# A change to a kernel

A Trainium2 kernel in raw Bass. Each change is traced through the code before it is run; then its result is given, and at the end why.

## The inputs

From the reference program:

~~~python
kernel_name = 'mk_sandwich_d1_jaxref_r4_866f90'
~~~

The reference program's inputs, by name, type and shape:

~~~text
L0_attn_hidden_states: float32 [8, 512, 512]
L0_attn_q_w: float32 [512, 512]
L0_attn_q_b: float32 [512]
L0_attn_k_w: float32 [32, 512]
L0_attn_k_b: float32 [32]
L0_attn_v_w: float32 [32, 512]
L0_attn_v_b: float32 [32]
L0_attn_o_w: float32 [512, 512]
L0_attn_o_b: float32 [512]
L0_ffn_router_weight: float32 [8, 512]
L0_ffn_gate_up_proj: float32 [8, 704, 512]
L0_ffn_down_proj: float32 [8, 512, 352]
L0_ffn_sh_gate_w: float32 [1408, 512]
L0_ffn_sh_up_w: float32 [1408, 512]
L0_ffn_sh_down_w: float32 [512, 1408]
L0_ffn_shared_gate_w: float32 [1, 512]
~~~

## The kernel

This version passes the check below. Parts that the changes do not touch are left out, as marked.

~~~python
import concourse.bass as bass
from concourse import mybir
from contextlib import ExitStack
F32 = mybir.dt.float32
F32R = mybir.dt.float32r
BF16 = mybir.dt.bfloat16
I32 = mybir.dt.int32
U32 = mybir.dt.uint32
ALU = mybir.AluOpType
ACT = mybir.ActivationFunctionType
AX_X = mybir.AxisListType.X
P = 128
S = 512
NB = 8
D = 512
C = D // P
QT = S // P
# ... lines 18 to 21 left out
R = E + 1
# ... lines 23 to 27 left out
TS = 512
# ... lines 29 to 35 left out
def line_of(shape, dt):
    size = 2 if dt == BF16 else 4
    for n in shape[1:]:
        size *= n
    return LINE if size % LINE == 0 else 32
class Steps:
    def __init__(self, engine, sem):
        self.engine, self.sem, self.n = engine, sem, 0
    def then_wait(self, instruction):
        instruction.then_inc(self.sem, 1)
        self.n += 1
        self.engine.wait_ge(self.sem, self.n)
class InverseStd:
    STEPS = 4 * NEWTON + 1
    def __init__(self, nc, sb, sem, name, constants):
        self.nc, self.constants = nc, constants
        self.stats = sb("stats" + name, [P, QT, 6])
        self.mean_var = sb("mean_var" + name, [P, QT, 2])
        self.half = sb("half" + name, [P, QT])
        self.bits = sb("bits" + name, [P, QT])
        self.t = sb("t" + name, [P, 3, QT])
        self.rstd = sb("rstd" + name, [P, QT])
        self.bias = sb("bias" + name, [P, QT])
        self.row_six = sem("row_six" + name)
        self.row_var = sem("row_var" + name)
        self.guessed = sem("guessed" + name)
        self.newton = sem("newton" + name)
        self.ready = sem("std_ready" + name)
# ... lines 64 to 72 left out
    def halve(self, n):
        self.nc.vector.wait_ge(self.row_var, 3 * n + 1)
        self.nc.vector.tensor_scalar(self.half[:], self.mean_var[:, :, 1], EPS, 0.5, ALU.add,
                                     ALU.mult).then_inc(self.row_var, 1)
    def shift_bits(self, n):
        self.nc.vector.wait_ge(self.row_var, 3 * n + 2)
        self.nc.vector.tensor_scalar(self.bits[:].bitcast(I32), self.half[:].bitcast(I32), 1, None,
# ... lines 80 to 84 left out
    def refine(self, n):
# ... lines 86 to 94 left out
        for k in range(NEWTON):
            step(a, y, y, ALU.mult)
            step(b, a, self.half[:], ALU.mult)
            step(a, three_halves, b, ALU.subtract)
            y_next = self.rstd[:] if k == NEWTON - 1 else y
# ... lines 100 to 106 stand in the diff
            return ctx.enter_context(nc.sbuf_tensor("at_" + name, shape, dt, align_bytes=line_of(shape, dt)))
        def sem(name):
            return ctx.enter_context(nc.semaphore("at_" + name))
        wq_s = [sb(f"wq{j}", [P, C, D], F32R) for j in range(2)]
        wvk_s = [sb(f"wvk{j}", [P, C, 2 * HD], F32R) for j in range(2)]
        wo_s = [sb(f"wo{j}", [P, C, D], F32R) for j in range(2)]
        wr_s = [sb(f"wr{j}", [P, C, R], F32R) for j in range(2)]
        qb_s = sb("qb", [P, C])
        vkb_s = sb("vkb", [2 * HD, 1])
        vks_s = sb("vks", [2 * HD, 1])
        vkbs_s = sb("vkbs", [2 * HD, 1])
        ob_s = sb("ob", [P, D])
        x_in = sb("x_in", [P, QT, D])
        x_res = sb("x_res", [P, QT, D])
        y = sb("y", [P, QT, D])
        xn2 = sb("xn2", [P, QT, D])
        xT = [sb(f"xT{j}", [P, C, S], F32R) for j in range(2)]
        vk = sb("vk", [2 * HD, S])
        vk_h = [sb(f"vk_h{j}", [2 * HD, S], F32R) for j in range(2)]
        q_h = [[sb(f"q_h{j}{r}", [P, S], F32R) for j in range(2)] for r in range(2)]
        Qs = sb("Qs", [3 * HD, H, S], F32R)
        Ks = sb("Ks", [3 * HD, S], F32R)
# ... lines 129 to 134 left out
        OT = [sb(f"OT{j}", [P, C, S], F32R) for j in range(2)]
        nmax = sb("nmax", [P, 3, QT])
        over_sum, mixed_f = sb("over_sum", [P, S]), sb("mixed_f", [P, S])
        ones = sb("ones", [P, P], F32R)
        norm = [InverseStd(nc, sb, sem, f"_{of}", norm_constants) for of in ("x", "projection", "x1")]
        lgT = over_sum[0:R, :]
        bank = [ctx.enter_context(nc.psum_tensor(f"at_bank{i}", [P, 512], F32)) for i in range(8)]
# ... lines 142 to 147 left out
        WEIGHTS = [(x_res[:, :, 0:2 * HD], wvk_s, wvk), (y[:], wq_s, wq), (xn2[:], wo_s, wo),
                   (x_res[:, :, 2 * HD:2 * HD + R], wr_s, wr)]
        b_in = sem("b_in")
        x_in_s, x_res_s = sem("x_in_s"), sem("x_res_s")
        q_moved = [sem(f"q_moved{c}") for c in range(C)]
# ... lines 153 to 159 stand in the diff
        rt_ps, lg_ps = sem("rt_ps"), sem("lg_ps")
        vk_high, inverted, mixed_taken = sem("vk_high"), sem("inverted"), sem("mixed_taken")
        max_ready, xT1_lo, xT2_lo, OT_lo = sem("max_ready"), sem("xT1_lo"), sem("xT2_lo"), sem("OT_lo")
        qkv_lo, v_ready, y_ready, lg_ready = sem("qkv_lo"), sem("v_ready"), sem("y_ready"), sem("lg_ready")
# ... lines 164 to 174 left out
        block = ctx.enter_context(nc.Block())
        def turns(engine, turn):
            turn(0, True, False)
            with engine.Fori(1, NB - 1) as b:
                turn(b, False, False)
            turn(NB - 1, False, True)
        def seq(dram, b):
            return dram[bass.ds(b, 1)].rearrange("o p t d -> p (o t) d")
        @block.sync
        def _(sp):
            sp.dma_start(x_in[:], seq(x, 0)).then_inc(x_in_s, 16)
            for part, (staged, _, dram) in enumerate(WEIGHTS[0:2]):
                sp.dma_start(staged, dram).then_inc(w_in[part], 16)
            sp.dma_start(qb_s[:], qb).then_inc(b_in, 16)
            sp.dma_start(vkb_s[:], vkb).then_inc(b_in, 16)
            sp.dma_start(ob_s[:], ob.partition_broadcast(P)).then_inc(b_in, 16)
            for part, (staged, _, dram) in enumerate(WEIGHTS[2:4]):
                sp.dma_start(staged, dram).then_inc(w_in[2 + part], 16)
            def store_x1(n):
                sp.wait_ge(x1_ready, QT * n + QT)
                sp.dma_start(seq(x1_out, n), y[:]).then_inc(x1_stored, 16)
# ... lines 196 to 201 stand in the diff
                    sp.dma_start(Ks[HD * at:HD * at + HD, :].bitcast(F32),
                                 vk_h[half][HD:2 * HD, :].bitcast(F32)).then_inc(k_moved, 16)
                for c in range(C + 1):
                    if c < C:
                        sp.wait_ge(qkv_lo, 5 * n + 2 + c)
                        for half in range(2):
                            sp.dma_start(q_dram[half, c], q_h[c % 2][half][:].bitcast(F32)).then_inc(q_spilled[c], 16)
                    if c > 0:
                        sp.wait_ge(q_spilled[c - 1], 32 * n + 32)
                        for at, half in ((0, 0), (1, 1), (2, 0)):
                            sp.dma_start(Qs[HD * at:HD * at + HD, HG * (c - 1):HG * c, :].bitcast(F32),
                                         q_dram[half, c - 1].rearrange("(g d) t -> d g t", g=HG)
# ... lines 214 to 217 left out
            def turn(b, first, last):
                if not last:
                    sp.wait_ge(xT1_ps, C * b + C)
                    sp.dma_start(x_in[:], seq(x, b + 1)).then_inc(x_in_s, 16)
                if not first:
                    sp.wait_ge(x1_ready, QT * b)
                    sp.dma_start(x_res[:], seq(x, b)).then_inc(x_res_s, 16)
                    store_x1(b - 1)
                if not last:
                    sp.wait_ge(shifted, 3 * H * b + 3 * H)
# ... lines 228 to 237 stand in the diff
            def split_product(out, w, x_, cols, xcols):
                n = 0
                for c in range(C):
# ... lines 241 to 245 left out
            def transpose_x(src, c, out, done):
                for t in range(QT):
                    last = nc.tensor.transpose(out[:, t * P:(t + 1) * P], src[:, t, c * P:(c + 1) * P], idf[:])
                last.then_inc(done, 1)
            def project_qkv(n, u, start=False):
# ... lines 251 to 256 left out
                if u == 0:
                    last = split_product(S_ps[0][0:2 * HD, :], wvk_s, xT, slice(0, 2 * HD), slice(0, S))
                else:
                    last = split_product(UNIT_PS[u][:], wq_s, xT, slice((u - 1) * P, u * P), slice(0, S))
                last.then_inc(qkv_ps, 1)
            def transpose_v(n):
                pe.wait_ge(pt_ready, 3 * H * n)
                pe.wait_ge(qkv_lo, 5 * n + 1)
                for j in range(QT):
                    last = nc.tensor.matmul(T_ps[0][:, j * HD:(j + 1) * HD], vk[0:HD, j * P:(j + 1) * P],
                                            idf[0:HD, 0:HD], start=True, stop=True)
# ... lines 268 to 270 left out
            for c in range(C):
                transpose_x(x_in, c, X_ps[c], xT1_ps)
# ... lines 273 to 279 left out
            def route(n):
                pe.wait_ge(xT2_lo, C * n + C)
                split_product(sum_ps[0:R, :], wr_s, xT, slice(0, R), slice(0, S)).then_inc(rt_ps, 1)
# ... lines 283 to 399 left out
            pe.wait_ge(lg_ready, NB)
# ... lines 401 to 404 left out
        def _(dve):
# ... lines 406 to 414 left out
            def low_x(n, c, ps, hi_sem, lo_sem):
                dve.wait_ge(hi_sem, C * n + c + 1)
                nc.vector.tensor_tensor(xT[1][:, c, :], ps[:], xT[0][:, c, :].bitcast(F32),
                                        ALU.subtract).then_inc(lo_sem, 1)
# ... lines 419 to 459 left out
            def take_projection(n, first):
                if not first:
                    dve.wait_ge(x1_stored, 16 * n)
# ... lines 463 to 559 left out
        def _(act):
# ... lines 561 to 564 left out
            def high_x(n, c, ps, ps_sem, hi_sem):
                act.wait_ge(ps_sem, C * n + c + 1)
                nc.scalar.activation(xT[0][:, c, :], ps[:], ACT.Copy).then_inc(hi_sem, 1)
# ... lines 568 to 589 left out
            for i in range(QT):
                normalize(x_in, x_in, 0, 0, i, x_normed)
            for c in range(C):
                high_x(0, c, X_ps[c], xT1_ps, xT1_hi)
# ... lines 594 to 605 left out
            def turn(b, first, last):
                def exp(h, tb):
                    act.wait_ge(shifted, 3 * H * b + 3 * h + tb + 1)
                    g = h // HG
                    if h % HG == 0 and tb == 0:
                        if g >= 2:
                            act.wait_ge(mixed, C * b + g - 1)
                        elif not first:
                            act.wait_ge(mixed, C * b)
                    nc.scalar.activation(PT[g % 2][:, h % HG, TFROM[tb]:TFROM[tb] + TW[tb]],
                                         T_ps[tb][:, 0:TW[tb]], ACT.Exp).then_inc(pt_ready, 1)
                for s in range(1, H + 1):
# ... lines 618 to 623 stand in the diff
                        high_mixed(b, C - 2)
                    for tb in range(3):
                        exp(s - 1, tb)
                    for i in (0, 1) if s % 2 == 0 else (2, 3):
                        if s in (8, 9) and not first:
                            normalize(y, y, 1, b - 1, i, y_normed)
                        if s in (12, 13) and not last:
                            normalize(x_in, x_in, 0, b + 1, i, x_normed)
# ... lines 632 to 637 left out
                if not first:
                    act.wait_ge(xn2_moved, 16 * b)
                    for i in range(QT):
# ... lines 641 to 646 stand in the diff
            turns(act, turn)
            for i in range(QT):
                normalize(y, y, 1, NB - 1, i, y_normed)
# ... lines 650 to 655 stand in the diff
        @block.gpsimd
        def _(pool):
            def add_residual(n, i):
# ... lines 659 to 661 left out
            def turn(b, first, last):
                for h in range(H):
                    pool.wait_ge(max_ready, 3 * H * b + 3 * h + 3)
                    if h >= 3:
                        pool.wait_ge(shifted, 3 * H * b + 3 * (h - 2))
                    elif not first:
                        pool.wait_ge(shifted, 3 * H * b)
                    nc.gpsimd.tensor_tensor(minus_max[h % 3][:], idf[:].unsqueeze(1).to_broadcast([P, QT, P]),
                                            nmax[:, h % 3, :].unsqueeze(2).to_broadcast([P, QT, P]),
                                            ALU.mult).then_inc(diagonal_ready, 1)
                    if h == 5 and not first:
                        norm[1].refine(b - 1)
                    if h == 8 and not last:
                        norm[0].refine(b + 1)
                    if 8 <= h < 8 + QT and not first:
                        add_residual(b - 1, h - 8)
                if not first:
                    norm[2].refine(b - 1)
            nc.gpsimd.memset(norm_constants[:, 0, :], 0.0)
            nc.gpsimd.memset(norm_constants[:, 1, :], 1.5)
            nc.gpsimd.memset(idf[:], 0.0)
# ... lines 683 to 685 left out
            nc.gpsimd.affine_select(out=idf[:], in_=idf[:], compare_op=ALU.not_equal, fill=1.0, base=0,
# ... lines 687 to 690 left out
            for k in range(2):
                nc.gpsimd.tensor_copy(idb[:, k, :], idf[:])
                nc.gpsimd.tensor_copy(mask[:, k, :], mask_f[:])
            nc.gpsimd.tensor_copy(ones[:], ones_f[:].rearrange("p t d -> p (t d)")).then_inc(made, 1)
            norm[0].refine(0)
            turns(pool, turn)
            norm[1].refine(NB - 1)
            for i in range(QT):
                add_residual(NB - 1, i)
            norm[2].refine(NB - 1)
def build_routing(nc, logits, gate, weight, slot, token_of_slot, tile_expert, weights):
    ctx = ExitStack()
    with ctx:
        def sb(name, shape, dt=F32):
            return ctx.enter_context(nc.sbuf_tensor("ro_" + name, shape, dt, align_bytes=line_of(shape, dt)))
        def sem(name):
            return ctx.enter_context(nc.semaphore("ro_" + name))
# ... lines 708 to 713 left out
        before = sb("before", [P, P], BF16)
# ... lines 715 to 759 left out
        def _(act):
            act.wait_ge(shifted, 1)
            nc.scalar.activation(prob[:], t1[:], ACT.Exp)
            nc.scalar.activation(gate[:], logits[:, :, E], ACT.Exp, scale=-1.0).then_inc(exponentials, 1)
# ... lines 764 to 783 left out
        def _(dve):
# ... lines 785 to 837 left out
            steps.then_wait(nc.vector.tensor_scalar(base[:], base[:], float(TS), None, ALU.mult))
# ... lines 839 to 863 left out
class GatedProducts:
    def __init__(self, nc, pe, rows, xT, act, gate_up_ps, out_ps, sems):
        self.nc, self.pe, self.rows, self.xT, self.act = nc, pe, rows, xT, act
        self.gate_up_ps, self.out_ps, self.s = gate_up_ps, out_ps, sems
        self.NC = len(rows)
    def gate_up(self, n, c, gate_cols, up_cols):
        pe, m = self.pe, self.rows[c]
        if c >= 2:
            pe.wait_ge(self.s["act_ready"], self.NC * n + c - 1)
# ... lines 873 to 879 left out
        last.then_inc(self.s["gate_up_done"], 1)
    def down(self, n, c, weights):
# ... lines 882 to 884 left out
        pe.wait_ge(self.s["act_ready"], self.NC * n + c + 1)
# ... lines 886 to 893 left out
    def transpose_x(self, src, c, idf):
        ps = self.gate_up_ps[1 - c // 2][c % 2]
        for t in range(QT):
            last = self.nc.tensor.transpose(ps[:, t * P:(t + 1) * P], src[:, t, c * P:(c + 1) * P], idf[:])
        last.then_inc(self.s["xT_done"], 1)
def high_x(nc, n, c, xT, gate_up_ps, s):
    nc.scalar.wait_ge(s["xT_done"], C * n + c + 1)
    nc.scalar.activation(xT[0][:, c, :], gate_up_ps[1 - c // 2][c % 2][:], ACT.Copy).then_inc(s["xT_hi"], 1)
def low_x(nc, n, c, xT, gate_up_ps, s):
    nc.vector.wait_ge(s["xT_hi"], C * n + c + 1)
    nc.vector.tensor_tensor(xT[1][:, c, :], gate_up_ps[1 - c // 2][c % 2][:], xT[0][:, c, :].bitcast(F32),
                            ALU.subtract).then_inc(s["xT_lo"], 1)
def gate_silu(nc, n, c, rows, silu, gate_up_ps, s):
    NC, m = len(rows), rows[c]
    nc.scalar.wait_ge(s["gate_up_done"], NC * n + c + 1)
    nc.scalar.wait_ge(s["act_ready"], NC * n + max(c - 1, 0))
    nc.scalar.activation(silu[c % 2][0:m, :], gate_up_ps[c % 2][0][0:m, :], ACT.Silu).then_inc(s["silu_ready"], 1)
def gate_times_up(nc, n, c, rows, silu, act, gate_up_ps, s):
    NC, m = len(rows), rows[c]
    nc.vector.wait_ge(s["silu_ready"], NC * n + c + 1)
    nc.vector.tensor_tensor(silu[c % 2][0:m, :], silu[c % 2][0:m, :], gate_up_ps[c % 2][1][0:m, :],
# ... lines 915 to 922 left out
    nc.vector.tensor_tensor(act[c % 2][1][0:m, :], silu[c % 2][0:m, :], act[c % 2][0][0:m, :].bitcast(F32),
                            ALU.subtract).then_inc(s["act_ready"], 1)
GATED_SEMS = ("xT_done", "xT_hi", "xT_lo", "gate_up_done", "silu_ready", "product", "act_ready", "down_done",
              "out_done", "out_taken")
class ExpertWeights:
    ROWS = [P] * (I_MOE // P) + [I_MOE % P]
    NC = len(ROWS)
    PIECES = [(0, k) for k in range(C)] + [(1, c) for c in range(NC)]
    TURN = [PIECES[0:3], PIECES[3:5], PIECES[5:7]]
    WN = len(PIECES)
    def __init__(self, nc, ctx, gu, dn, tile_expert):
        def sb(name, shape, dt=F32):
            return ctx.enter_context(nc.sbuf_tensor("ex_" + name, shape, dt, align_bytes=line_of(shape, dt)))
        self.nc, self.gu, self.dn, self.tile_expert = nc, gu, dn, tile_expert
        self.whole = [sb("gu_in", [P, C, 2 * I_MOE]), sb("dn_in", [P, self.NC, D])]
        self.gu_s = [[sb(f"gu{r}{j}", [P, C, 2 * I_MOE], F32R) for j in range(2)] for r in range(2)]
        self.dn_s = [[sb(f"dn{r}{j}", [P, self.NC, D], F32R) for j in range(2)] for r in range(2)]
        self.loaded, self.hi, self.lo = [ctx.enter_context(nc.semaphore("ex_w_" + what))
                                         for what in ("loaded", "hi", "lo")]
    def load(self, sp, n):
        e = sp.value_load(self.tile_expert[0:1, bass.ds(n, 1)], min_val=0, max_val=E - 1)
        full, last = (self.NC - 1) * P, self.ROWS[-1]
        gu_in, dn_in = self.whole
        sp.dma_start(gu_in[:], self.gu[bass.ds(e, 1)].rearrange("o p k i -> p (o k) i")).then_inc(self.loaded, 16)
        sp.dma_start(dn_in[:, 0:self.NC - 1, :], self.dn[bass.ds(e, 1), 0:full].rearrange(
            "o (c p) d -> p (o c) d", p=P)).then_inc(self.loaded, 16)
        sp.dma_start(dn_in[0:last, self.NC - 1, :], self.dn[bass.ds(e, 1), full:I_MOE].rearrange(
            "o p d -> (o p) d")).then_inc(self.loaded, 16)
# ... lines 951 to 954 left out
    def split_hi(self, n, r, q):
        self.nc.scalar.wait_ge(self.loaded, 48 * n + 48)
        self.nc.scalar.activation(self.piece(q, r, 0), self.piece(q), ACT.Copy).then_inc(self.hi, 1)
    def split_lo(self, n, r, q):
        self.nc.vector.wait_ge(self.hi, self.WN * n + q + 1)
# ... lines 960 to 977 stand in the diff
        sp.dma_start(t[:, :, P:2 * P], self.shu[:, :, cols]).then_inc(done, 16)
        sp.dma_start(t[:, 0:2, 2 * P:4 * P], self.shd[:, c, :].rearrange("p (a d) -> p a d", a=2)).then_inc(done, 16)
def build_experts(nc, xn, weights, ys, token_of_slot, stored, stage, idf):
    ctx = ExitStack()
    with ctx:
        def sb(name, shape, dt=F32):
            return ctx.enter_context(nc.sbuf_tensor("ex_" + name, shape, dt, align_bytes=line_of(shape, dt)))
        def sem(name):
            return ctx.enter_context(nc.semaphore("ex_" + name))
        rows, NC, WN, TURN = weights.ROWS, weights.NC, weights.WN, weights.TURN
        xg = [sb(f"xg{r}", [P, QT, D]) for r in range(2)]
        index = [sb(f"index{r}", [P, QT], U32) for r in range(2)]
        xT = [sb(f"xT{j}", [P, C, TS], F32R) for j in range(2)]
        silu = [sb(f"silu{r}", [P, TS]) for r in range(2)]
        act_s = [[sb(f"act{r}{j}", [P, TS], F32R) for j in range(2)] for r in range(2)]
        y_out = stage.yk[1]
        bank = [ctx.enter_context(nc.psum_tensor(f"ex_bank{i}", [P, 512], F32)) for i in range(8)]
        gate_up_ps, out_ps = [bank[0:2], bank[2:4]], bank[4:8]
# ... lines 996 to 998 left out
        block = ctx.enter_context(nc.Block())
        def turns(engine, turn):
            with engine.Fori(0, NT // 2) as pair:
                turn(2 * pair, 0, False)
                turn(2 * pair + 1, 1, False)
            turn(NT - 1, 0, True)
        @block.sync
        def _(sp):
            def turn(n, r, last):
                if not last:
# ... lines 1009 to 1015 stand in the diff
                sp.dma_start(ys[bass.ds(n, 1)].rearrange("o p t d -> p (o t) d"), y_out[:]).then_inc(stored, 16)
            turns(sp, turn)
        @block.gpsimd
        def _(pool):
            def gather(n, r, uses):
                nc.gpsimd.tensor_copy(index[r][:], token_of_slot[:, bass.ds(QT * n, QT)]).then_inc(index_ready[r], 1)
                pool.wait_ge(index_ready[r], 1)
                pool.wait_ge(index_ready[r], uses)
                for t in range(QT):
                    pool.indirect_dma_start(out=xg[r][:, t, :], out_offset=None, in_=xn,
                                            in_offset=bass.IndirectOffsetOnAxis(ap=index[r][:, t:t + 1], axis=0)
# ... lines 1027 to 1029 left out
            with pool.Fori(2, NT // 2 + 1) as uses:
                pool.wait_ge(s["xT_done"], 2 * C * uses - 3 * C)
                gather(2 * uses - 2, 0, uses)
                pool.wait_ge(s["xT_done"], 2 * C * uses - 2 * C)
                gather(2 * uses - 1, 1, uses)
            pool.wait_ge(s["xT_done"], C * (NT - 2))
            gather(NT - 1, 0, NT // 2 + 1)
        @block.tensor
        def _(pe):
            g = GatedProducts(nc, pe, rows, xT, act_s, gate_up_ps, out_ps, s)
            pe.wait_ge(gathered[0], 16 * QT)
            for c in range(C):
                g.transpose_x(xg[0], c, idf)
            def turn(n, r, last):
                def gate(c):
                    return lambda j, k: weights.gu_s[r][j][:, k, c * P:c * P + rows[c]]
                def up(c):
                    return lambda j, k: weights.gu_s[r][j][:, k, I_MOE + c * P:I_MOE + c * P + rows[c]]
                pe.wait_ge(s["xT_lo"], C * n + C)
                pe.wait_ge(weights.lo, WN * n + WN)
                for c in range(NC):
                    g.gate_up(n, c, gate(c), up(c))
                    if c == NC - 1 and not last:
                        pe.wait_ge(gathered[1 - r], 16 * QT * ((n - r) // 2 + 1 + r) if isinstance(n, int)
                                   else 8 * QT * (n - r) + 16 * QT * (1 + r))
                        pe.wait_ge(s["act_ready"], NC * n + NC - 1)
                        g.transpose_x(xg[1 - r], 0, idf)
                        g.transpose_x(xg[1 - r], 1, idf)
                    if c > 0:
                        g.down(n, c - 1, lambda k: weights.dn_s[r][k][0:rows[c - 1], c - 1, :])
                if not last:
                    pe.wait_ge(s["act_ready"], NC * n + NC)
                    g.transpose_x(xg[1 - r], 2, idf)
                    g.transpose_x(xg[1 - r], 3, idf)
                g.down(n, NC - 1, lambda k: weights.dn_s[r][k][0:rows[NC - 1], NC - 1, :])
            turns(pe, turn)
        @block.scalar
        def _(act):
            for c in range(C):
                high_x(nc, 0, c, xT, gate_up_ps, s)
            def turn(n, r, last):
                q = 0
                for c in range(NC):
                    gate_silu(nc, n, c, rows, silu, gate_up_ps, s)
                    if not last:
                        for _ in TURN[c]:
                            if q == 0:
                                act.wait_ge(s["out_done"], QT * n)
                            weights.split_hi(n + 1, 1 - r, q)
                            q += 1
                if not last:
                    for c in range(C):
                        high_x(nc, n + 1, c, xT, gate_up_ps, s)
                act.wait_ge(stored, 16 * n)
                for i in range(QT):
                    act.wait_ge(s["out_done"], QT * n + i + 1)
                    nc.scalar.activation(y_out[:, i, :], out_ps[i][:], ACT.Copy).then_inc(s["out_taken"], 1)
            turns(act, turn)
        @block.vector
        def _(dve):
            for q in range(WN):
                weights.split_lo(0, 0, q)
            for c in range(C):
                low_x(nc, 0, c, xT, gate_up_ps, s)
            def turn(n, r, last):
                q = 0
                for c in range(NC):
                    gate_times_up(nc, n, c, rows, silu, act_s, gate_up_ps, s)
                    if not last:
                        for _ in TURN[c]:
                            weights.split_lo(n + 1, 1 - r, q)
                            q += 1
                if not last:
                    for c in range(C):
                        low_x(nc, n + 1, c, xT, gate_up_ps, s)
            turns(dve, turn)
def build_shared(nc, stage, ys, ys_stored, x1, out, gate, weight, slot, idf, norm_constants):
    ctx = ExitStack()
    with ctx:
        def sb(name, shape, dt=F32):
            return ctx.enter_context(nc.sbuf_tensor("sh_" + name, shape, dt, align_bytes=line_of(shape, dt)))
        def sem(name):
            return ctx.enter_context(nc.semaphore("sh_" + name))
        NC = I_SH // P
        rows = [P] * NC
# ... lines 1115 to 1122 stand in the diff
        index = sb("index", [P, 2, QT], U32)
        scales = sb("scales", [P, 3, QT])
        norm = InverseStd(nc, sb, sem, "", norm_constants)
        bank = [ctx.enter_context(nc.psum_tensor(f"sh_bank{i}", [P, 512], F32)) for i in range(8)]
        gate_up_ps, out_ps = [bank[0:2], bank[2:4]], bank[4:8]
        s = {name: sem(name) for name in GATED_SEMS}
        w_hi, w_lo, x1_in, stored = sem("w_hi"), sem("w_lo"), sem("x1_in"), sem("stored")
# ... lines 1130 to 1132 left out
        block = ctx.enter_context(nc.Block())
        def seq(dram, b):
            return dram[bass.ds(b, 1)].rearrange("o p t d -> p (o t) d")
        def turns(engine, turn):
# ... lines 1137 to 1182 stand in the diff
            return [(gate_s[j][:, :, cols], t[:, :, 0:P]), (up_s[j][:, :, cols], t[:, :, P:2 * P]),
                    (dn_s[j][:, c, :].rearrange("p (a d) -> p a d", a=2), t[:, 0:2, 2 * P:4 * P])]
        @block.scalar
        def _(act):
            def split_hi(c):
                act.wait_ge(stage.loaded[c % 2], 48 * (c // 2) + 48)
                for dst, src in pieces(c, 0):
# ... lines 1190 to 1197 stand in the diff
            def normalize(b):
                for i in range(QT):
                    act.wait_ge(norm.ready, b + 1)
                    nc.scalar.activation(f[:, i, :], f[:, i, :], ACT.Identity, bias=norm.bias[:, i:i + 1],
                                         scale=norm.rstd[:, i:i + 1]).then_inc(normed, 1)
            def turn(b, last, begun=0):
                for c in range(begun, NC):
# ... lines 1205 to 1213 stand in the diff
                    act.wait_ge(s["out_done"], QT * b + i + 1)
                    nc.scalar.activation(f[:, i, :], out_ps[i][:], ACT.Copy,
                                         scale=scales[:, 2, i:i + 1]).then_inc(s["out_taken"], 1)
            turn(0, False, NC - 1)
            with act.Fori(1, NB - 1) as b:
                turn(b, False)
            turn(NB - 1, True)
            normalize(NB - 1)
        @block.vector
        def _(dve):
            def split_lo(c):
                dve.wait_ge(w_hi, c + 1)
                for (dst, src), (high, _) in zip(pieces(c, 1), pieces(c, 0)):
# ... lines 1227 to 1234 stand in the diff
            def add_picks(b, i):
                if i > 0:
                    norm.await_stats(b, i)
# ... lines 1238 to 1246 left out
            def first_guess(b):
                norm.await_stats(b)
                nc.vector.memset(norm.half[:], 0.0)
# ... lines 1250 to 1253 left out
            def turn(b, last, begun=0):
                for c in range(begun, NC):
                    gate_times_up(nc, b, c, rows, silu, act_s, gate_up_ps, s)
                    if begun == 0 and c < QT:
# ... lines 1258 to 1266 stand in the diff
            with dve.Fori(1, NB - 1) as b:
                turn(b, False)
            turn(NB - 1, True)
            for i in range(QT):
                add_picks(NB - 1, i)
            first_guess(NB - 1)
        @block.gpsimd
        def _(pool):
            def turn(b, turns_begun):
                nc.gpsimd.tensor_copy(index[:], slot[:, :, bass.ds(QT * b, QT)]).then_inc(index_ready, 1)
                pool.wait_ge(w_lo, NC)
                pool.wait_ge(index_ready, turns_begun)
                for i in range(QT):
                    for k in range(2):
                        pool.indirect_dma_start(out=yk[k][:, i, :], out_offset=None, in_=ys,
                                                in_offset=bass.IndirectOffsetOnAxis(ap=index[:, k, i:i + 1], axis=0)
                                                ).then_inc(gathered[i], 16)
                norm.refine(b)
                for i in range(QT):
                    pool.wait_ge(normed, QT * b + i + 1)
                    pool.wait_ge(x1_in, 16 * b + 16)
                    nc.gpsimd.tensor_tensor(f[:, i, :], f[:, i, :], yk[0][:, i, :], ALU.add).then_inc(finished, 1)
            pool.wait_ge(ys_stored, 16 * NT)
            with pool.Fori(1, NB + 1) as turns_begun:
                turn(turns_begun - 1, turns_begun)
def build_layer(nc, x, wq, wvk, wo, wr, qb, vkb, ob, gu, dn, shg, shu, shd, out):
    def scratch(name, rows):
# ... lines 1294 to 1299 stand in the diff
            return ctx.enter_context(nc.sbuf_tensor(name, shape, dt, align_bytes=line_of(shape, dt)))
# ... lines 1301 to 1307 stand in the diff
        slot = sb("slot", [P, 2, NTT], I32)
# ... lines 1309 to 1315 stand in the diff
            build_experts(nc, xn, weights, ys.rearrange("(n t p) d -> n p t d", t=QT, p=P), token_of_slot,
                          ys_stored, stage, idf)
        build_shared(nc, stage, ys, ys_stored, by_sequence(x1), by_sequence(out), gate, weight, slot, idf,
                     norm_constants)
def kernel(**inputs):
# ... lines 1321 to 1324 left out
    def chunked(w):
        return np.ascontiguousarray(w.T.reshape(-1, P, w.shape[0]).transpose(1, 0, 2))
    arrays = {
        "x_in": a["hidden_states"].reshape(NB * S, D),
# ... lines 1329 to 1342 left out
    args = [nc.dram_tensor(k, v.shape, F32, kind="ExternalInput").ap() for k, v in arrays.items()]
    out = nc.dram_tensor("out", (NB * S, D), F32, kind="ExternalOutput").ap()
    build_layer(nc, *args, out)
    r = run_bass_kernel_spmd(nc, [arrays], core_ids=[0])
    return r.results[0]["out"].reshape(NB, S, D)
~~~

## The check

Each version is built for the chip and then run in the instruction-level simulator with its race detector on. The run must end, and the outputs must be finite and agree with the reference within bounds. A version can fail by a data race, a semaphore race, a deadlock, NaN or inf, wrong values, a read of memory that it has not written, or a refusal by the build. The simulator fills memory that was never written with NaN and refuses most reads of bytes that still belong to an earlier tile.

## Change 1, to the kernel above

~~~diff
--- before.py
+++ after.py
@@ -100,7 +100,7 @@
             step(y_next, y, a, ALU.mult)
         step(b, self.mean_var[:, :, 0], self.rstd[:], ALU.mult)
         self.nc.gpsimd.tensor_tensor(self.bias[:], zero, b, ALU.subtract).then_inc(self.ready, 1)
-def build_attention(nc, x, wq, wvk, wo, wr, qb, vkb, ob, x1_out, xn_out, logits, idf, idb, mask, norm_constants):
+def build_attention(nc, x, wq, wvk, wo, wr, qb, vkb, ob, x1_out, xn_out, xnT_out, logits, idf, idb, mask, norm_constants):
     ctx = ExitStack()
     with ctx:
         def sb(name, shape, dt=F32):
@@ -153,7 +153,7 @@
         q_spilled = [sem(f"q_spilled{c}") for c in range(C)]
         k_moved = sem("k_moved")
         q_dram = nc.dram_tensor("q_dram", (2, C, P, S), F32, kind="Internal").ap()
-        x1_stored = sem("x1_stored")
+        x1_stored, xnT_stored = sem("x1_stored"), sem("xnT_stored")
         scores, shifted, summed, mixed, projected = (sem("scores"), sem("shifted"), sem("summed"), sem("mixed"),
                                                      sem("projected"))
         xT1_ps, qkv_ps, v_ps, xT2_ps = sem("xT1_ps"), sem("qkv_ps"), sem("v_ps"), sem("xT2_ps")
@@ -196,6 +196,11 @@
             def store_xn(n):
                 sp.wait_ge(xn_ready, QT * n + QT)
                 sp.dma_start(seq(xn_out, n), xn2[:]).then_inc(xn2_moved, 16)
+            def store_xnT(n):
+                sp.wait_ge(xT2_lo, C * n + C)
+                for half in range(2):
+                    sp.dma_start(xnT_out[bass.ds(n, 1), half].rearrange("o p c t -> p (o c) t"),
+                                 xT[half][:].bitcast(F32)).then_inc(xnT_stored, 16)
             def move_qkv(n):
                 sp.wait_ge(qkv_lo, 5 * n + 1)
                 for at, half in ((0, 0), (1, 0), (2, 1)):
@@ -228,10 +233,13 @@
                     move_qkv(b + 1)
                 if not first:
                     store_xn(b - 1)
+                    store_xnT(b - 1)
             turns(sp, turn)
             store_x1(NB - 1)
             store_xn(NB - 1)
+            store_xnT(NB - 1)
             sp.wait_ge(x1_stored, 16 * NB)
+            sp.wait_ge(xnT_stored, 32 * NB)
             sp.wait_ge(xn2_moved, 16 * NB + 16)
         @block.tensor
         def _(pe):
@@ -618,6 +626,8 @@
                     if s - 3 in AV_STEP[:C - 2]:
                         high_mixed(b, AV_STEP.index(s - 3), first)
                     if s == H and not last:
+                        if not first:
+                            act.wait_ge(xnT_stored, 32 * (b - 1))
                         for c in range(C):
                             high_x(b + 1, c, X_ps[c], xT1_ps, xT1_hi)
                     if s == H:
@@ -641,6 +651,8 @@
                         normalize(xn2, y, 2, b - 1, i, xn_ready)
                 high_mixed(b, C - 1)
                 if not first:
+                    if last:
+                        act.wait_ge(xnT_stored, 32 * (b - 1))
                     for c in range(C):
                         high_x(b - 1, c, X_ps[c], xT2_ps, xT2_hi)
                     take_lgT(b - 1)
@@ -650,6 +662,7 @@
             act.wait_ge(xn2_moved, 16 * NB)
             for i in range(QT):
                 normalize(xn2, y, 2, NB - 1, i, xn_ready)
+            act.wait_ge(xnT_stored, 32 * (NB - 1))
             for c in range(C):
                 high_x(NB - 1, c, X_ps[c], xT2_ps, xT2_hi)
             take_lgT(NB - 1)
@@ -960,18 +973,22 @@
         self.nc.vector.tensor_tensor(self.piece(q, r, 1), self.piece(q), self.piece(q, r, 0).bitcast(F32),
                                      ALU.subtract).then_inc(self.lo, 1)
 class SharedStage:
-    def __init__(self, nc, ctx, xn, shg, shu, shd):
-        def sb(name, shape):
-            return ctx.enter_context(nc.sbuf_tensor("sh_" + name, shape, F32, align_bytes=line_of(shape, F32)))
+    def __init__(self, nc, ctx, xnT, shg, shu, shd):
+        def sb(name, shape, dt=F32):
+            return ctx.enter_context(nc.sbuf_tensor("sh_" + name, shape, dt, align_bytes=line_of(shape, dt)))
         def sem(name):
             return ctx.enter_context(nc.semaphore("sh_" + name))
-        self.xn, self.shg, self.shu, self.shd = xn, shg, shu, shd
-        self.x_in, self.f = sb("x_in", [P, QT, D]), sb("f", [P, QT, D])
+        self.xnT, self.shg, self.shu, self.shd = xnT, shg, shu, shd
+        self.xT = [[sb(f"xT{r}{half}", [P, C, TS], F32R) for half in range(2)] for r in range(2)]
+        self.f = sb("f", [P, QT, D])
         self.yk = [sb(f"yk{k}", [P, QT, D]) for k in range(2)]
         self.weights = [self.f, self.yk[0]]
-        self.x_loaded, self.loaded = sem("x_loaded"), [sem(f"w_loaded{r}") for r in range(2)]
-    def load_x(self, sp, b):
-        sp.dma_start(self.x_in[:], self.xn[bass.ds(b, 1)].rearrange("o p t d -> p (o t) d")).then_inc(self.x_loaded, 16)
+        self.x_loaded = [sem(f"x_loaded{r}") for r in range(2)]
+        self.loaded = [sem(f"w_loaded{r}") for r in range(2)]
+    def load_x(self, sp, b, r):
+        for half in range(2):
+            sp.dma_start(self.xT[r][half][:].bitcast(F32), self.xnT[bass.ds(b, 1), half].rearrange("o p c t -> p (o c) t")
+                         ).then_inc(self.x_loaded[r], 16)
     def load_weights(self, sp, c):
         t, done, cols = self.weights[c % 2], self.loaded[c % 2], slice(c * P, (c + 1) * P)
         sp.dma_start(t[:, :, 0:P], self.shg[:, :, cols]).then_inc(done, 16)
@@ -1009,7 +1026,8 @@
                     sp.wait_ge(weights.lo, WN * n + WN)
                     weights.load(sp, n + 1)
                 else:
-                    stage.load_x(sp, 0)
+                    for b in range(2):
+                        stage.load_x(sp, b, b)
                     for c in range(2):
                         stage.load_weights(sp, c)
                 sp.wait_ge(s["out_taken"], QT * n + QT)
@@ -1115,8 +1133,7 @@
         gate_s = [sb(f"gate{j}", [P, C, I_SH], F32R) for j in range(2)]
         up_s = [sb(f"up{j}", [P, C, I_SH], F32R) for j in range(2)]
         dn_s = [sb(f"dn{j}", [P, NC, D], F32R) for j in range(2)]
-        x_in, f = stage.x_in, stage.f
-        xT = [sb(f"xT{j}", [P, C, TS], F32R) for j in range(2)]
+        f = stage.f
         silu = [sb(f"silu{r}", [P, TS]) for r in range(2)]
         act_s = [[sb(f"act{r}{j}", [P, TS], F32R) for j in range(2)] for r in range(2)]
         yk = stage.yk
@@ -1137,46 +1154,42 @@
             with engine.Fori(0, NB - 1) as b:
                 turn(b, False)
             turn(NB - 1, True)
+        def pairs(engine, turn):
+            turn(0, 0, 0, False)
+            with engine.Fori(0, NB // 2 - 1) as pair:
+                turn(2 * pair + 1, 1, pair, False)
+                turn(2 * pair + 2, 0, pair + 1, False)
+            turn(NB - 1, 1, NB // 2 - 1, True)
         @block.sync
         def _(sp):
             for c in range(2, NC):
                 sp.wait_ge(w_lo, c - 1)
                 stage.load_weights(sp, c)
-            def turn(b, last):
-                if not last:
-                    sp.wait_ge(s["xT_done"], C * b + C)
-                    stage.load_x(sp, b + 1)
+            def turn(b, r, pair, last):
+                if not isinstance(b, int) or 1 <= b < NB - 1:
+                    sp.wait_ge(s["gate_up_done"], NC * b)
+                    stage.load_x(sp, b + 1, 1 - r)
                 sp.wait_ge(added, 2 * QT * b + 2 * QT)
                 sp.dma_start(yk[0][:], seq(x1, b)).then_inc(x1_in, 16)
                 sp.wait_ge(finished, QT * b + QT)
                 sp.dma_start(seq(out, b), f[:]).then_inc(stored, 16)
-            turns(sp, turn)
+            pairs(sp, turn)
             sp.wait_ge(stored, 16 * NB)
         @block.tensor
         def _(pe):
-            g = GatedProducts(nc, pe, rows, xT, act_s, gate_up_ps, out_ps, s)
-            pe.wait_ge(stage.x_loaded, 16)
-            for c in range(C):
-                g.transpose_x(x_in, c, idf)
-            def turn(b, last):
-                pe.wait_ge(s["xT_lo"], C * b + C)
+            products = [GatedProducts(nc, pe, rows, stage.xT[r], act_s, gate_up_ps, out_ps, s) for r in range(2)]
+            def turn(b, r, pair, last):
+                g = products[r]
+                pe.wait_ge(stage.x_loaded[r], 32 * (pair + 1))
                 for c in range(NC):
-                    pe.wait_ge(w_lo, c + 1)
+                    if isinstance(b, int) and b == 0:
+                        pe.wait_ge(w_lo, c + 1)
                     g.gate_up(b, c, lambda j, k: gate_s[j][:, k, c * P:(c + 1) * P],
                               lambda j, k: up_s[j][:, k, c * P:(c + 1) * P])
-                    if c == NC - 1 and not last:
-                        pe.wait_ge(stage.x_loaded, 16 * b + 32)
-                        pe.wait_ge(s["act_ready"], NC * b + NC - 1)
-                        g.transpose_x(x_in, 0, idf)
-                        g.transpose_x(x_in, 1, idf)
                     if c > 0:
                         g.down(b, c - 1, lambda k: dn_s[k][:, c - 1, :])
-                if not last:
-                    pe.wait_ge(s["act_ready"], NC * b + NC)
-                    g.transpose_x(x_in, 2, idf)
-                    g.transpose_x(x_in, 3, idf)
                 g.down(b, NC - 1, lambda k: dn_s[k][:, NC - 1, :])
-            turns(pe, turn)
+            pairs(pe, turn)
         def pieces(c, j):
             r, cols = c % 2, slice(c * P, (c + 1) * P)
             t = stage.weights[r]
@@ -1190,8 +1203,6 @@
                     last = nc.scalar.activation(dst, src, ACT.Copy)
                 last.then_inc(w_hi, 1)
             split_hi(0)
-            for c in range(C):
-                high_x(nc, 0, c, xT, gate_up_ps, s)
             for c in range(1, NC):
                 split_hi(c)
                 gate_silu(nc, 0, c - 1, rows, silu, gate_up_ps, s)
@@ -1205,9 +1216,6 @@
                     gate_silu(nc, b, c, rows, silu, gate_up_ps, s)
                     if c == 6 and begun == 0:
                         normalize(b - 1)
-                if not last:
-                    for c in range(C):
-                        high_x(nc, b + 1, c, xT, gate_up_ps, s)
                 act.wait_ge(scales_ready, b + 1)
                 act.wait_ge(stored, 16 * b)
                 for i in range(QT):
@@ -1227,8 +1235,6 @@
                     last = nc.vector.tensor_tensor(dst, src, high.bitcast(F32), ALU.subtract)
                 last.then_inc(w_lo, 1)
             split_lo(0)
-            for c in range(C):
-                low_x(nc, 0, c, xT, gate_up_ps, s)
             for c in range(1, NC):
                 split_lo(c)
                 gate_times_up(nc, 0, c - 1, rows, silu, act_s, gate_up_ps, s)
@@ -1258,9 +1264,6 @@
                         add_picks(b - 1, c)
                     if begun == 0 and c == QT:
                         first_guess(b - 1)
-                if not last:
-                    for c in range(C):
-                        low_x(nc, b + 1, c, xT, gate_up_ps, s)
                 nc.vector.tensor_copy(scales[:, 0:2, :], weight[:, :, bass.ds(QT * b, QT)])
                 nc.vector.tensor_copy(scales[:, 2, :], gate[:, bass.ds(QT * b, QT)]).then_inc(scales_ready, 1)
             turn(0, False, NC - 1)
@@ -1294,6 +1297,7 @@
         return nc.dram_tensor(name, (rows, D), F32, kind="Internal").ap()
     def by_sequence(dram):
         return dram.rearrange("(b t p) d -> b p t d", t=QT, p=P)
+    xnT = nc.dram_tensor("xnT", (NB, 2, P, C, S), F32, kind="Internal").ap()
     x1, xn, ys = scratch("x1", NB * S), scratch("xn", NB * S), scratch("ys", NT * TS)
     with ExitStack() as ctx:
         def sb(name, shape, dt=F32):
@@ -1301,7 +1305,7 @@
         idf, idb, mask = sb("idf", [P, P]), sb("idb", [P, 2, P], BF16), sb("mask", [P, 2, P], BF16)
         norm_constants = sb("norm_constants", [P, 2, QT])
         logits = sb("logits", [P, NTT, R])
-        build_attention(nc, by_sequence(x), wq, wvk, wo, wr, qb, vkb, ob, by_sequence(x1), by_sequence(xn),
+        build_attention(nc, by_sequence(x), wq, wvk, wo, wr, qb, vkb, ob, by_sequence(x1), by_sequence(xn), xnT,
                         logits, idf, idb, mask, norm_constants)
         gate = sb("gate", [P, NTT])
         weight = sb("weight", [P, 2, NTT])
@@ -1309,7 +1313,7 @@
         token_of_slot = sb("token_of_slot", [P, SC], I32)
         tile_expert = sb("tile_expert", [1, NT], I32)
         ys_stored = ctx.enter_context(nc.semaphore("ys_stored"))
-        stage = SharedStage(nc, ctx, by_sequence(xn), shg, shu, shd)
+        stage = SharedStage(nc, ctx, xnT, shg, shu, shd)
         with ExitStack() as inner:
             weights = ExpertWeights(nc, inner, gu, dn, tile_expert)
             build_routing(nc, logits, gate, weight, slot, token_of_slot, tile_expert, weights)
~~~

### Trace

1. Hunks in order.
- `build_attention` gains `xnT_out`, and a semaphore `xnT_stored`.
- SP gains `store_xnT(n)`: two DMAs from `xT[0]`, `xT[1]` to DRAM, called after `store_xn`, with a closing wait of `32 * NB`.
- Act gains three waits on `xnT_stored`, ahead of `high_x`.
- `SharedStage` drops `x_in` and gets `xT[r][half]` (four tensors of 8 KiB per partition) and two `x_loaded` semaphores.
- The last expert turn loads sequences 0 and 1.
- `build_shared` drops its own `xT`, the transposes, `high_x`/`low_x` and the `xT_lo` wait. `pairs` alternates `r`.
- `build_layer` adds DRAM `xnT` of (8, 2, 128, 4, 512).

2. Shapes and names. `xnT_out[bass.ds(n, 1), half]` leaves (1, P, C, S), rearranged to `p (o c) t` = [128, 4, 512], equal to `xT[half]`. `.bitcast(F32)` on the SBUF side makes both sides float32, so SP is not asked to cast; the Trainium skill allows casts only from GpSimd. The destination form `self.xT[r][half][:].bitcast(F32)` is how `Ks` and `Qs` are already filled. The call passes `by_sequence(xn), xnT, logits`, matching the signature. SBUF names are `sh_xT00` to `sh_xT11`, and the old `sh_xT0` and `sh_xT1` are gone.

3. Is the content equal to what shared used to compute? `transpose_x` in attention writes `out[:, t*P:(t+1)*P]` from `src[:, t, c*P:(c+1)*P]`, the same layout as `GatedProducts.transpose_x`. The high part is an ACT Copy into F32R, and the low part is the difference. The printed `normalize(xn2, y, 2, ...)` fills the tensor that `store_xn` sends. The PE line transposing `xn2` is left out, but `route` consumes this xT as the normalized x1.

4. Could `xT` be overwritten while `store_xnT` reads it? Writers per act turn are xT1(b+1) at s == H, then xT2(b-1) at the end.
- Turn 0: `first`, no store exists.
- Turn 1: wait 0; xT1(2) written; then xT2(0); SP stores 0.
- Turn 2: wait 32, store 0 landed, xT1(3) may overwrite; then xT2(1), with no earlier store outstanding.
- Turn 6: wait 160, stores 0 to 4.
- Turn 7: s == H is skipped, so `if last` waits 192, stores 0 to 5, before xT2(6).
- Epilogue: 224, stores 0 to 6, before xT2(7).

The DVE writes `xT[1]` only after `hi_sem`, behind the same act wait. Every writer is covered.

5. Can those sums be met by a later DMA's increments, two DMAs sharing a semaphore? Store b-1 waits `xT2_lo >= C*(b-1)+C`, produced only after act has passed its wait in turn b. At that wait at most 32*(b-1) can exist, so the value needs both halves of every earlier store complete. The SP final wait of 256 is likewise the maximum.

6. Can the added SP wait deadlock? In turn b, SP issues the x_in load for b+1, the x_res load, `store_x1(b-1)`, `move_qkv(b+1)` and `store_xn(b-1)` before `store_xnT(b-1)`. `xT2_lo` for b-1 comes from the end of turn b; its printed inputs are xn2 and X_ps. The next SP instruction is the load for b+2, consumed in turn b+1. Act in turn b+1 waits for store b-1, already ahead on SP. The exact PE and DVE positions are left out, but act finishes `take_lgT(b-1)` in turn b, and `route(n)` waits `xT2_lo`, so the chain ends in that turn.

7. First reads in shared. SP waited for 256 before attention ended, so `xnT` is complete before the expert block. `stage` lives in the outer stack beside `weights`, so expert buffers do not overlay it. The PE waits `stage.x_loaded[r] >= 32 * (pair + 1)`: b=0: r 0, 32; b=1: r 1, 32; b=2: r 0, pair+1 = 1, 64; b=3: r 1, 64; b=6: r 0, 128; b=7: r 1, pair 3, 128. Loads: 0 and 1 early, then SP turns 1 to 6 load 2 to 7; each r gets four, 128 in all.

8. Does a load overwrite xT under matmuls? SP turn 1 waits `gate_up_done >= NC`, sequence 0 done, then writes xT[0]. Turn 6 waits 6·NC, so sequence 5 is finished with xT[1], and sequence 7 goes there. Matmuls complete in program order, as the Trainium skill states, so the increment on the last matmul covers earlier reads. Load 4 needs `gate_up_done >= 3*NC`, after the PE's wait for 64; no increment is ambiguous.

9. Does SP's order hang shared? SP turn 0 waits `added` and `finished` of sequence 0, made during turn 1, which needs only the preloaded xT[1]. SP turn 1 then issues load 2 before waiting `added` of sequence 1, made in turn 2. The same step repeats to turn 6, and turn 7 loads nothing.

10. Removed waits: the PE lost `act_ready` waits of NC*b+NC-1 and NC*b+NC, and `gate_up` waits only when c >= 2. What protects banks 0 to 3 at c = 0, 1 of the next turn? `down(b, NC-1)` precedes on the PE with `pe.wait_ge(self.s["act_ready"], self.NC * n + c + 1)` = NC*b+NC. `act_ready` follows the DVE's reading of the up bank, which follows `silu_ready` and ACT's reading of the gate bank. All four banks are free. `act_s` reuse is also ordered: the next `gate_up_done` follows that down product on PE.

11. The DVE lost its `xT_hi` wait. Scales written at the end of turn b+1 against ACT's read in turn b: `gate_times_up` waits `silu_ready`, which ACT issues after its output copies. `norm.half` in `first_guess(b-1)`: ACT's `normalize(b-2)` waited `norm.ready` before that same silu. Both close.

12. `w_lo` waited only at b == 0: that turn covers c+1 up to NC, and weights never change afterwards. This also precedes `out_done`, so ACT's writing of f follows the weight splits.

13. Space: experts grow by 24 KiB and shared by 8 KiB. NC is 3 in experts, so I_MOE < 384: weights at most 5·(12256+6144) B, about 90 KiB; plus stage 56, xg 16, xT 16, silu 4 and act 8 gives about 190 KiB plus small tables, below about 208. I_SH's line and the routing buffers are unprinted; the routing total cannot be formed.

14. Weighing: the riskiest new access is the `store_xnT` read against later `high_x` writes, closed by the three `xnT_stored` waits, the `if last` one included. The bank reuse is closed by the wait in `down`. What remains is unprinted space and queue positions. The forecast is a pass.

Verdict before the run: it passes the check (chance of passing: 83 in 100).

### Result

The version passed the check. It also gave the right result on a Trainium2 chip.

## Why change 1 passed

A near version failed with a data race:

~~~text
RaceCondition: Single-core race (core 0)
WRITE(at_xT0) without proper synchronization with prior op READ(at_xT0) that updates at_xnT_stored to 176, but this WRITE only waited on at_xnT_stored >= 160. The prior op is SDMA packets on HWDGE queue of SP (qSPDynamicHW) engines 0,1,2,3,4,5,6,7,8,9,10,11,12,13,14,15 (#228 on engine 0).
Prior Instruction I-224 :  SP DMACopy out=[dt.float32@xnT_set:R[SP_tmp_222][[2048, 128], [1, 2048]], R64[SP_bcreg1_lo:SP_bcreg1_hi]] in=[dt.float32@at_xT0_set:[[2048, 128], [1, 2048]], R64[SP_bcreg1_lo:SP_bcreg1_hi]] queue=qSPDynamicHW mode=Copy oob_is_err=True cce_op=AluOpType.bypass single_packet=False ant_dge_precooked=True  update:S[at_xnT_stored]+=16
[cut]
~~~

From that version to this one:

~~~diff
--- before.py
+++ after.py
@@ -652,4 +652,6 @@
                 high_mixed(b, C - 1)
                 if not first:
+                    if last:
+                        act.wait_ge(xnT_stored, 32 * (b - 1))
                     for c in range(C):
                         high_x(b - 1, c, X_ps[c], xT2_ps, xT2_hi)
@@ -661,4 +663,5 @@
             for i in range(QT):
                 normalize(xn2, y, 2, NB - 1, i, xn_ready)
+            act.wait_ge(xnT_stored, 32 * (NB - 1))
             for c in range(C):
                 high_x(NB - 1, c, X_ps[c], xT2_ps, xT2_hi)
~~~

The easiest place to break is the reuse of attention's `xT` while SP's `store_xnT` still reads it. In a middle turn, act's `32 * (b - 1)` wait at `s == H` covers both later writes: xT1(b+1) and, at the end of the turn, xT2(b-1). Turn 7 skips that block because of `not last`, and the epilogue never enters a turn. Each therefore needs its own wait: `if last:` gives 192 in turn 7, and `32 * (NB - 1)` gives 224 before xT2(7).

The near version lacks just these two. Act's last wait on `xnT_stored` there is 160, in turn 6, which covers stores 0 to 4. Store 5 raises the count to 176 and then 192, so the reported READ that "updates at_xnT_stored to 176" is its first half. The WRITE "only waited on at_xnT_stored >= 160". Its instruction is cut, but it is likely turn 7's `high_x(b - 1, ...)`.

The rule comes from the code and the message: a write into `xT` must be ordered after the store that reads it, here by a wait for that store's full count. The Trainium skill adds that only a DMA's full 16 means completion. Act's order also holds `low_x`, which waits on `hi_sem`. This version passed the check and gave the right result on the chip. No chip result is given for the near version.

The trace in hindsight. The forecast was right. Step 4 decided it: it ran turns 0, 1, 2, 6, 7 and the epilogue and reached 160, which the near version also has, and 192 and 224, the very two waits it lacks. Step 5 closed the shared semaphore, since each wait equals the maximum possible count.

Step 7 is false in "`stage` lives in the outer stack beside `weights`": `ExpertWeights(nc, inner, gu, dn, tile_expert)` puts the weights in the inner stack, and only `stage` is in `ctx`. Its conclusion stands.

Steps 3, 6 and 13 leaned on left-out lines: the PE transposes of `xn2`, the PE and DVE positions, and I_SH with the routing buffers. The pass settles the content, the deadlock doubt and the space.

To carry over. When a new DMA reads a reused buffer inside a loop with peeled first and last turns, check the wait before every later write separately: a wait placed under `not last` protects neither the last turn nor the epilogue from a store that its value does not cover.
